# A change to a kernel

A Trainium2 kernel in raw Bass for eight cores. Each change is traced through the code before it is run; then its result is given, and at the end why.

## The inputs

From the reference program:

~~~python
kernel_name = 'mk_adaln_d1_jaxref_1024_7c2897'
def setup_inputs(seed: int = 0):
    np.random.seed(seed)
    _w = jnp.asarray
    def _L0_attn_setup():
        import jax, jax.numpy as jnp
        import numpy as np
        B, L, D = (4, 4096, 1024)
        NEG_BIG = -1e+30
        def log_g(x):
            return jnp.where(x >= 0.0, jnp.log(jax.nn.relu(x) + 0.5), -jax.nn.softplus(-x))
        key = jax.random.key(seed)
        ks = jax.random.split(key, 4)
        std = np.sqrt(2.0 / D)
        x = jax.random.normal(ks[0], (B, L, D), dtype=jnp.float32)
        W_f = jax.random.normal(ks[1], (D, D), dtype=jnp.float32) * std
        W_i = jax.random.normal(ks[2], (D, D), dtype=jnp.float32) * std
        W_h = jax.random.normal(ks[3], (D, D), dtype=jnp.float32) * std
        b_f = jnp.zeros((D,), dtype=jnp.float32)
        b_i = jnp.zeros((D,), dtype=jnp.float32)
        b_h = jnp.zeros((D,), dtype=jnp.float32)
        return {'x': x, 'W_f': W_f, 'b_f': b_f, 'W_i': W_i, 'b_i': b_i, 'W_h': W_h, 'b_h': b_h}
    _L0_attn_in = _L0_attn_setup()
    def _L0_ffn_setup():
        import jax, jax.numpy as jnp
        import numpy as np
        QB = 127.0
        EPS = 1e-05
        def _ste(x, q):
            return x + jax.lax.stop_gradient(q - x)
        def bitlinear(x, W, b):
            w_scale = jnp.clip(jnp.mean(jnp.abs(W)), EPS, None)
            Wq = _ste(W, jnp.clip(jnp.round(W / w_scale), -1.0, 1.0) * w_scale)
            x_scale = jnp.clip(jnp.max(jnp.abs(x), axis=-1, keepdims=True), EPS, None)
            xq = _ste(x, jnp.clip(jnp.round(x * (QB / x_scale)), -QB - 1.0, QB) * (x_scale / QB))
            return jnp.einsum('bnd,hd->bnh', xq, Wq) + b
        key = jax.random.key(seed)
        k0, k1, k2 = jax.random.split(key, 3)
        B, N, D = (8, 4096, 1024)
        H = int(D * 4.0)
        x = jax.random.normal(k0, (B, N, D), dtype=jnp.float32)
        W1 = jax.random.normal(k1, (H, D), dtype=jnp.float32) * 0.02
        b1 = jnp.zeros((H,), dtype=jnp.float32)
        W2 = jax.random.normal(k2, (D, H), dtype=jnp.float32) * 0.02
        b2 = jnp.zeros((D,), dtype=jnp.float32)
        return {'x': x, 'W1': W1, 'b1': b1, 'W2': W2, 'b2': b2}
    _L0_ffn_in = _L0_ffn_setup()
    _L0_c = _w((lambda *s: np.random.randn(*s).astype(np.float32) * 0.05)(8, 1024))
    _L0_wmod = _w((lambda *s: np.random.randn(*s).astype(np.float32) * 0.05)(1024, 6 * 1024) * (1024 ** -0.5))
    _d = {
        "L0_attn_x": _L0_attn_in["x"],
        "L0_attn_W_f": _L0_attn_in["W_f"],
        "L0_attn_b_f": _L0_attn_in["b_f"],
        "L0_attn_W_i": _L0_attn_in["W_i"],
        "L0_attn_b_i": _L0_attn_in["b_i"],
        "L0_attn_W_h": _L0_attn_in["W_h"],
        "L0_attn_b_h": _L0_attn_in["b_h"],
        "L0_ffn_W1": _L0_ffn_in["W1"],
        "L0_ffn_b1": _L0_ffn_in["b1"],
        "L0_ffn_W2": _L0_ffn_in["W2"],
        "L0_ffn_b2": _L0_ffn_in["b2"],
        "L0_c": _L0_c,
        "L0_wmod": _L0_wmod,
    }
    _x0 = _d["L0_attn_x"]
    _d["L0_attn_x"] = jax.random.normal(jax.random.fold_in(jax.random.key(seed), 1), (8, 2048, 1024), dtype=_x0.dtype)
    del _x0
    return _d
~~~

## The kernel

This version passes the check below. Parts that the changes do not touch are left out, as marked.

~~~python
import numpy as np
import concourse.bass as bass
import concourse.mybir as mybir
from concourse.bass_utils import run_bass_kernel_spmd
F32 = mybir.dt.float32
BF16 = mybir.dt.bfloat16
F16 = mybir.dt.float16
FP8 = mybir.dt.float8e4
U16 = mybir.dt.uint16
AF = mybir.ActivationFunctionType
ALU = mybir.AluOpType
AX = mybir.AxisListType
B, L, D, HID = 8, 2048, 1024, 4096
KC = D // 128
HC = HID // 128
NT = 512
# ... lines 17 to 22 stand in the diff
MAGIC = 12582912.0
class Count:
    def __init__(self):
        self.n = 0
# ... lines 27 to 43 stand in the diff
        jobs += [("mod", 40 + i), ("abs", 1, 20 + i)]
    jobs += [("abs", 1, i) for i in range(28, 32)]
    jobs += [("tern", 1, i) for i in range(32)]
    return jobs
# ... lines 48 to 53 stand in the diff
        return nc.dram_tensor(name, shape, dt, kind="ExternalInput").ap()
    xL = din("xL", [T, 128, KC * NT])
    cpack = din("cpack", [128, 68])
    idn = din("idn", [128, 128])
    wmx = din("wmx", [KC, 128, 3 * 1024])
    w1T = din("w1T", [HC, 128, 1024])
    w2T = din("w2T", [HC, 128, 1024])
    wmodC = din("wmodC", [48, 128, 1024])
    cB = din("cB", [128, 1024])
    out_img = nc.dram_tensor("out_img", [KC, 128, L], F32, kind="ExternalOutput").ap()
    w2qd = nc.dram_tensor("w2qd", [KC, 128, HC * 128], FP8, kind="Internal").ap()
    def sb(name, shape, dt):
        return nc.alloc_sbuf_tensor(name, shape, dt).ap()
    X = sb("X", [128, T * KC * NT], BF16)
    HS = [sb("HS0", [128, KC * NT], BF16), sb("HS1", [128, KC * NT], BF16)]
    W1Q = sb("W1Q", [128, HC * 1024], FP8)
# ... lines 70 to 72 left out
    IDF = sb("IDF", [128, 128], F32)
    IDB = sb("IDB", [128, 128], BF16)
    ONB = sb("ONB", [128, 128], BF16)
    ONF = sb("ONF", [128, 128], F32)
    MB = sb("MB", [128, NT], BF16)
    RB = sb("RB", [128, NT], BF16)
    MSQ = sb("MSQ", [128, NT], F32)
    B127 = sb("B127", [128, NT], BF16)
# ... lines 81 to 99 stand in the diff
    WSV = sb("WSV", [128, 2], F32)
    WSI = sb("WSI", [128, 2], F32)
    STM = sb("STM", [128, 4], F32)
    STR = sb("STR", [128, 4], F32)
# ... lines 104 to 110 stand in the diff
    CBC = W1Q[:, 20 * 1024:24 * 1024].bitcast(F32)
# ... lines 112 to 137 stand in the diff
    sCN = sem("consts")
    sON = sem("ones")
    sX = [sem("x_tile%d" % t) for t in range(T)]
    sMW = [sem("mw%d" % e) for e in range(KC)]
# ... lines 142 to 146 left out
    sA = sem("act_chain")
    sSil = sem("silu_c")
# ... lines 149 to 155 stand in the diff
    sVr = sem("ln_var")
    sRs = sem("ln_rstd")
    sNa = sem("ln_norm_dve")
# ... lines 159 to 171 stand in the diff
    sTm = sem("tern_round")
    sTq = sem("tern_sign")
# ... lines 174 to 176 left out
    sDg = sem("scale_diag")
    sBc = sem("scale_bc")
    sBv = sem("scale_evac")
    sXq = sem("x_quant")
# ... lines 181 to 187 left out
    def xt(t, k=None, n=1):
        o = t * KC * NT
        if k is None:
            return X[:, o:o + KC * NT]
        return X[:, o + k * NT:o + (k + n) * NT]
    def ch(buf, k, n=1):
        return buf[:, k * NT:(k + n) * NT]
    def wide(ap, n):
        return ap.rearrange("p (n c) -> p n c", n=n)
    def rep(ap, n):
        return ap.unsqueeze(1).to_broadcast([128, n, NT])
    def slot(s):
        return MODC[:, s * 8:(s + 1) * 8]
    def ring_slot(n):
        return RG[n % RING]
    def ring_wait(E, n):
        E.wait_ge(sRing[n % RING], 16 * (n // RING + 1))
    def item_abs(m, i):
        return job_index("abs", m, i)
    def item_tern(m, i):
        return job_index("tern", m, i)
    def wait_ring_free(E, n):
# ... lines 210 to 212 left out
        job = JOBS[p]
        if job[0] == "mod":
            E.wait_ge(sMod, job[1] + 1)
# ... lines 216 to 222 stand in the diff
            return wmodC[job[1]]
        return (w1T if job[1] == 0 else w2T)[job[2]]
    def sync_program(E):
        def load_item(n):
            wait_ring_free(E, n)
            E.dma_start(out=ring_slot(n), in_=job_source(n)).then_inc(sRing[n % RING], 16)
# ... lines 229 to 233 left out
        def load_w2q(n):
            d = n % KC
# ... lines 236 to 243 stand in the diff
                load_item(t2 + 4 * d + i)
            if d >= 2:
# ... lines 246 to 255 left out
        E.wait_ge(sOD[0], 16 * (T * KC // 2))
        E.wait_ge(sOD[1], 16 * (T * KC // 2))
    def gpsimd_program(E):
# ... lines 259 to 274 stand in the diff
            E.wait_ge(sWsc, m + 1)
            E.tensor_scalar(ring_slot(n), ring_slot(n), WSI[:, m:m + 1], MAGIC,
                            ALU.mult, ALU.add).then_inc(sTm, 1)
# ... lines 278 to 286 left out
                store_w2q(d - 1)
        store_w2q(KC - 1)
# ... lines 289 to 338 stand in the diff
                E.wait_ge(sTq, 2 * p + 2)
            if p == 0:
# ... lines 341 to 348 left out
        def ffn2_group(t, d):
# ... lines 350 to 358 left out
            for kc in range(HC):
                if d == 0 and kc % 4 == 0:
                    E.wait_ge(sHq, 8 * t + kc // 4 + 1)
                i = E.matmul(PS[4 + n % 2][:, :], W2S[n % 2][:, kc * 128:(kc + 1) * 128],
                             ch(H1[t % 2], kc), start=(kc == 0), stop=(kc == HC - 1))
            i.then_inc(sF2, 1)
# ... lines 365 to 402 stand in the diff
            if p == 1:
                E.wait_ge(sBv, 1)
                E.wait_ge(sX2, 16)
                stats(5, xt(1))
            if p == 11:
                E.wait_ge(sMn, 6)
                E.wait_ge(sVr, 6)
# ... lines 410 to 412 left out
        for p in range(NP):
            ffn1_pair(1, p)
            if p == 3:
                E.wait_ge(sBv, 2)
# ... lines 417 to 419 left out
            if p == 13:
                E.wait_ge(sBv, 3)
                E.wait_ge(sX2, 24)
# ... lines 423 to 425 left out
        for t in range(T):
            for d in range(KC):
# ... lines 428 to 432 left out
                if t < 2 and d == 2:
                    E.wait_ge(sVr, 7 + t)
                    scale_bcast(3 + 2 * t)
                if t < 2 and d == 4:
                    E.wait_ge(sBv, 4 + 2 * t)
# ... lines 438 to 440 left out
                if t == 2 and d == 0:
                    E.wait_ge(sBv, 7)
# ... lines 443 to 445 left out
            if t < 2:
                for p in range(NP):
                    ffn1_pair(t + 2, p)
                    if t == 0 and p == 12:
                        E.wait_ge(sBv, 5)
                        E.wait_ge(sX2, 32)
                        stats(7, xt(3))
    def scalar_program(E):
# ... lines 454 to 460 stand in the diff
            slot_sq = SQ if n < 5 else HS[(n % 4) % 2]
            if 1 <= n < 5:
                E.wait_ge(sSt, n)
            E.activation(ch(slot_sq, 4 * half, 4), src, AF.Square).then_inc(sSq, 1)
        def mean(n):
# ... lines 466 to 500 stand in the diff
            E.activation(ring_slot(n), ring_slot(n), AF.Abs,
                         accum_out=ABS[m][:, i:i + 1]).then_inc(sAbA, 1)
        def tern_sign(m, i):
            n = item_tern(m, i)
            E.wait_ge(sTm, 32 * m + i + 1)
            if m == 0:
                if i == 20:
                    E.wait_ge(sCb, 1)
                dst = W1Q[:, i * 1024:(i + 1) * 1024]
            else:
                d = i // 4
                if i == 0:
                    E.wait_ge(sMod, 48)
                dst = W2S[d % 2][:, (i % 4) * 1024:(i % 4 + 1) * 1024]
                if i % 4 == 0:
                    E.wait_ge(sX2, 32)
                    if d >= 2:
                        E.wait_ge(sF2, d - 1)
                        E.wait_ge(sWs[d % 2], 16 * (d // 2))
            E.activation(dst, ring_slot(n), AF.Sign, bias=-MAGIC,
# ... lines 521 to 528 stand in the diff
                E.wait_ge(sX2, 32)
            if p == 0 and t >= 2:
                E.wait_ge(sF2, 8 * (t - 1))
            E.wait_ge(sE1, g + 1)
            for c in range(2):
                hc = 2 * p + c
                E.activation(ch(H1[t % 2], hc), ch(ET[g % 2], c), AF.Gelu,
                             bias=B1V[:, hc:hc + 1]).then_inc(sGe, 1)
        E.wait_ge(sX[0], 16)
        squares(0, 0, xt(0, 0, 4))
        squares(0, 1, xt(0, 4, 4))
        mean(0)
# ... lines 541 to 585 stand in the diff
                for r in range(2):
                    tern_sign(0, n_tern)
# ... lines 588 to 597 left out
        n_abs = 8
# ... lines 599 to 631 left out
    def vector_program(E):
        q_ = Count()
        def small(i):
            i.then_inc(sV, q_.up())
        def settle():
            E.wait_ge(sV, q_.n)
# ... lines 638 to 655 stand in the diff
            E.wait_ge(sRs, n + 1)
            small(E.tensor_tensor(wide(ch(buf, 4 * half, 4), 4), wide(src, 4), rep(MB, 4),
                                  ALU.subtract))
        def norm_mul(n, half, last):
            buf = HS[(n % 4) % 2]
            settle()
            i = E.tensor_tensor(wide(ch(buf, 4 * half, 4), 4), wide(ch(buf, 4 * half, 4), 4),
                                rep(RB, 4), ALU.mult)
            if last:
                i.then_inc(sNa, 1)
            else:
                small(i)
        def affine(n, k, mul, add, done):
            c = ch(HS[(n % 4) % 2], k)
            E.tensor_scalar(c, c, mul[:, k:k + 1], add[:, k:k + 1], ALU.mult,
                            ALU.add).then_inc(done, 1)
        def sign_floor(dst, src, extra):
            small(E.tensor_scalar(dst[:], src, 0.0, 2.0, ALU.is_ge, ALU.mult))
            small(E.tensor_scalar(TMPa[:], src, -1.0, None, ALU.mult))
            settle()
            small(E.tensor_scalar(dst[:], dst[:], -1.0, extra, ALU.add, ALU.mult))
            small(E.tensor_tensor(TMPa[:], TMPa[:], src, ALU.max))
# ... lines 678 to 725 stand in the diff
            if m == 1:
                small(E.tensor_scalar(GBW[:], GB[:], WSV[:, 1:2], None, ALU.mult))
                settle()
        mc_ = Count()
        def combine(c, mx):
            settle()
            if c >= 1:
                E.wait_ge(sTp, c)
                E.wait_ge(sBc, c)
            E.tensor_tensor(MC, mx[:, 0:NT], mx[:, NT:2 * NT], ALU.max).then_inc(sMc, mc_.up())
        def scales(c, m):
# ... lines 737 to 743 stand in the diff
            small(E.reciprocal(STR[:], STM[:]))
            settle()
# ... lines 746 to 749 left out
                                  VB[:].unsqueeze(2).to_broadcast([128, 4, 128]), ALU.mult))
            settle()
# ... lines 752 to 758 stand in the diff
            c = wide(ch(buf, k, 4), 4)
            c16 = wide(ch(buf, k, 4).bitcast(F16), 4)
            small(E.tensor_tensor(c16, c, rep(B127, 4), ALU.mult))
            settle()
            E.tensor_scalar(c, c16, MAGIC, -MAGIC, ALU.add, ALU.add).then_inc(done, 1)
        def h2_norm(n, half):
            t = n - 4
            norm_sub(n, half, xt(t, 4 * half, 4))
            norm_mul(n, half, half == 1)
            if half == 0:
                settle()
            else:
                E.wait_ge(sNa, n + 1)
            for k in range(4 * half, 4 * half + 4):
                affine(n, k, CB1, slot(3), sH2)
# ... lines 774 to 776 left out
        def h2_max(n):
            buf = HS[(n % 4) % 2]
            tmp = SQ[:, 0:2 * NT] if n == 4 else AB
            E.wait_ge(sH2, 8 * (n - 3))
            E.wait_ge(sMc, mc_.n)
            settle()
            magnitude(LMX[:], ch(buf, 0, 2))
            for k in (2, 4, 6):
                settle()
                magnitude(tmp, ch(buf, k, 2))
                settle()
                small(E.tensor_tensor(LMX[:], LMX[:], tmp, ALU.max))
        def x_quant(t, c):
            E.wait_ge(sBv, c + 1)
            quant(HS[t % 2], 0, sXq)
            quant(HS[t % 2], 4, sXq)
# ... lines 793 to 800 stand in the diff
                            rep(BS1[t % 2], 2), ALU.mult).then_inc(sE1, 1)
# ... lines 802 to 812 left out
        def h_quant(t, c, k):
            if k == 0:
                E.wait_ge(sBv, c + 1)
            quant(H1[t % 2], 4 * k, sHq)
        def out_evac(t, d):
# ... lines 818 to 822 left out
            E.scalar_tensor_tensor(o, PS[4 + n % 2][:, :], GBW[:, d:d + 1], BS2[t % 2][:],
                                   ALU.mult, ALU.mult).then_inc(sO1, 1)
# ... lines 825 to 873 stand in the diff
        settle()
# ... lines 875 to 975 stand in the diff
                h2_norm(5, 0)
# ... lines 977 to 988 left out
        for p in range(NP):
# ... lines 990 to 992 left out
            if p == 12:
                E.wait_ge(sMod, 48)
# ... lines 995 to 1060 left out
def kernel(L0_attn_x, L0_attn_W_f, L0_attn_b_f, L0_attn_W_i, L0_attn_b_i,
# ... lines 1062 to 1072 left out
    b1 = np.asarray(L0_ffn_b1, dtype=np.float32)
# ... lines 1074 to 1079 left out
    mix = [lay_lhsT(W, KC, KC) for W in (W_f, W_i, W_h)]
# ... lines 1081 to 1113 left out
~~~

## The check

Each version is built for the chip and then run in the instruction-level simulator with its race detector on. The run must end, and the outputs must be finite and agree with the reference within bounds. A version can fail by a data race, a semaphore race, a deadlock, NaN or inf, wrong values, a read of memory that it has not written, or a refusal by the build. The simulator fills memory that was never written with NaN and refuses most reads of bytes that still belong to an earlier tile.

## Change 1, to the kernel above

~~~diff
--- before.py
+++ after.py
@@ -17,6 +17,7 @@
 T = L // NT
 NP = HC // 2
 RING = 5
+PRE = 15
 EPS_LN = 1e-5
 EPS_Q = 1e-5
 QB = 127.0
@@ -27,17 +28,19 @@
     def up(self):
         self.n += 1
         return 1
+ABS_PLAN = {2: "dmaaaammdm", 3: "maaadmmdmd", 4: "dmaaaammdm", 5: "maaadmmdmd", 6: "daaaaddd"}
+ABS_KIND = "".join(c for h in range(2, 7) for c in ABS_PLAN[h] if c != "m")
 def stream_jobs():
-    jobs = [("mod", j) for j in range(24)]
-    n = 0
-    for half, cnt in enumerate((7, 7, 7, 7)):
-        mods = [("mod", 24 + 4 * half + i) for i in range(4)]
-        for i in range(cnt):
-            jobs.append(("abs", 0, n))
-            n += 1
-            if i % 2 == 0:
-                jobs.append(mods.pop(0))
-    jobs += [("abs", 0, i) for i in range(28, 32)]
+    jobs = [("mod", j) for j in range(PRE, 24)]
+    n, m = 0, 24
+    for half in range(2, 7):
+        for c in ABS_PLAN[half]:
+            if c == "m":
+                jobs.append(("mod", m))
+                m += 1
+            else:
+                jobs.append(("abs", 0, n))
+                n += 1
     jobs += [("tern", 0, i) for i in range(32)]
     jobs += [("abs", 1, i) for i in range(20)]
     for i in range(8):
@@ -48,6 +51,25 @@
 JOBS = stream_jobs()
 def job_index(kind, *args):
     return JOBS.index((kind,) + args)
+def bank_users():
+    users = [("st", 0, 0), ("st", 0, 1)]
+    for q in range(4 * 2 * T):
+        users += [("mix", q, gi) for gi in range(3)]
+        t, e = q // 8, q % 8
+        if e == (5 if t == 0 else 4) and t < 3:
+            users += [("st", t + 1, 0), ("st", t + 1, 1)]
+        if q == 8 * 2 + 5:
+            users += [("st", 4, 0), ("st", 4, 1)]
+        if q == 8 * 3 + 3:
+            users += [("abs",)]
+        if q == 8 * 3 + 6:
+            users += [("tp",)]
+        if q == 8 * 3 + 7:
+            users += [("bc", 0), ("bc", 1)]
+    return users
+USERS = bank_users()
+def bank_pos(*user):
+    return USERS.index(user)
 def build_nc():
     nc = bass.Bass("TRN2", target_bir_lowering=False)
     def din(name, shape, dt=F32):
@@ -81,19 +103,17 @@
     BS1a = sb("BS1a", [128, NT], F32)
     SX = sb("SX", [128, 4 * NT], F32)
     LMX = sb("LMX", [128, 2 * NT], BF16)
-    GA2 = sb("GA2", [128, KC], F32)
     MODC = sb("MODC", [128, 48], F32)
     CA1 = sb("CA1", [128, KC], F32)
     CB1 = sb("CB1", [128, KC], F32)
-    GA4 = sb("GA4", [128, KC], F32)
+    GAN = sb("GAN", [128, KC], F32)
     GB = sb("GB", [128, KC], F32)
     GBW = sb("GBW", [128, KC], F32)
     B2G = sb("B2G", [128, KC], F32)
     TMPa = sb("TMPa", [128, KC], F32)
     NBF = sb("NBF", [128, KC], F32)
     NBI = sb("NBI", [128, KC], F32)
-    BHH = sb("BHH", [128, KC], F32)
-    BH2 = sb("BH2", [128, KC], F32)
+    BHP = sb("BHP", [128, KC], F32)
     KL = sb("KL", [128, KC], F32)
     ABS = [sb("ABS1", [128, HC], F32), sb("ABS2", [128, HC], F32)]
     ASUM = sb("ASUM", [128, 2], F32)
@@ -104,7 +124,6 @@
     VB = sb("VB", [128, 4], BF16)
     BS1 = [BS1a, SX[:, 0:NT]]
     BS2 = [SX[:, NT:2 * NT], SX[:, 2 * NT:3 * NT]]
-    DGF = SX[:, 3 * NT:4 * NT]
     MC = MSQ[:, 0:256].bitcast(BF16)
     DGB = MSQ[:, 256:512].bitcast(BF16)
     SQ = W1Q[:, 24 * 1024:32 * 1024].bitcast(BF16)
@@ -112,26 +131,24 @@
     def kib(a, b):
         return R[:, a * 512:b * 512]
     def mw(e):
-        base = {5: 72, 6: 32, 7: 38}.get(e, 6 * e)
-        return kib(base, base + 6)
-    TT = [kib(30, 31), kib(31, 32)]
-    GP = [kib(44 + 2 * i, 46 + 2 * i).bitcast(F32) for i in range(6)]
-    GP.append(kib(78, 80).bitcast(F32))
-    NG = len(GP)
-    S = [SX[:], kib(56, 64).bitcast(F32)]
-    AE, BE = kib(64, 68), kib(68, 72)
-    LB = kib(80, 88).bitcast(F32)
+        return kib(6 * e, 6 * e + 6)
+    G = [kib(48, 56).bitcast(F32), kib(56, 64).bitcast(F32)]
+    S = [kib(64, 72).bitcast(F32), SX[:]]
+    LT = [kib(72, 80).bitcast(F32), kib(80, 88).bitcast(F32)]
+    PRM = [W1Q[:, i * 4096:(i + 1) * 4096].bitcast(F32) for i in range(5)]
+    PRM += [kib(48 + 4 * i, 52 + 4 * i).bitcast(F32) for i in range(10)]
     H1 = [kib(0, 32), kib(32, 64)]
     ET = [kib(64, 68).bitcast(F32), kib(68, 72).bitcast(F32)]
     MX, AB = kib(72, 74), kib(74, 76)
     OT = [kib(76, 78).bitcast(F32), kib(78, 80).bitcast(F32)]
     W2S = [kib(80, 84).bitcast(FP8), kib(84, 88).bitcast(FP8)]
     CBG = kib(80, 84).bitcast(F32)
+    DGF = [kib(72, 74).bitcast(F32)] + [SX[:, 3 * NT:4 * NT]] * 7
     PSALL = nc.alloc_psum_tensor("PS", [128, 8 * NT], F32).ap()
     PS = [PSALL[:, i * NT:(i + 1) * NT] for i in range(8)]
     BFV, BIV, BHV = CPF[:, 0:8], CPF[:, 8:16], CPF[:, 16:24]
     B1V, B2V = CPF[:, 24:56], CPF[:, 56:64]
-    for col, val in ((64, EPS_LN), (65, 1.0), (66, -MAGIC), (67, 0.0)):
+    for col, val in ((64, EPS_LN), (65, -0.5), (66, -MAGIC), (67, 0.0)):
         nc.const_aps.register(F32, val, CPF[:, col:col + 1])
     def sem(name):
         return nc.alloc_semaphore(name)
@@ -149,7 +166,7 @@
     sCb = sem("c_copied")
     sMod = sem("mod_done")
     sGa = sem("ga_done")
-    sDb = sem("wh_doubled")
+    sPr = [sem("early_mod%d" % i) for i in range(PRE)]
     sSq = sem("ln_squares")
     sSt = sem("ln_stats")
     sMn = sem("ln_mean")
@@ -159,13 +176,11 @@
     sHh = sem("h_ready")
     sMix = sem("mix_mm")
     sEvA = sem("mix_evac_act")
-    sG = sem("gate_g")
-    sLn = sem("gate_ln")
     sD = sem("gate_diff")
-    sTh = sem("gate_tanh")
-    sVv = sem("gate_v")
+    sTh = sem("gate_sigmoid")
     sX2 = sem("x2")
     sAbA = sem("abs_act")
+    sAbD = sem("abs_dve")
     sAsum = sem("abs_sum")
     sAmm = sem("abs_mm")
     sWsc = sem("w_scale")
@@ -216,7 +231,31 @@
         elif job[0] == "tern":
             E.wait_ge(sTq, 32 * job[1] + job[2] + 1)
         else:
-            E.wait_ge(sAbA, 32 * job[1] + job[2] + 1)
+            wait_abs(E, job[1], job[2])
+    def wait_abs(E, m, i):
+        if m == 1:
+            E.wait_ge(sAbA, ABS_KIND.count("a") + i + 1)
+        elif ABS_KIND[i] == "a":
+            E.wait_ge(sAbA, ABS_KIND[:i + 1].count("a"))
+        else:
+            E.wait_ge(sAbD, ABS_KIND[:i + 1].count("d"))
+    def bank(*user):
+        return PS[bank_pos(*user) % 8]
+    def wait_bank_free(E, *user):
+        pos = bank_pos(*user) - 8
+        if pos < 0:
+            return
+        u = USERS[pos]
+        if u[0] == "mix":
+            E.wait_ge(sEvA, 3 * u[1] + u[2] + 1)
+        elif u[0] == "st" and u[2] == 0:
+            E.wait_ge(sMn, u[1] + 1)
+        elif u[0] == "st":
+            E.wait_ge(sVr, u[1] + 1)
+        elif u[0] == "abs":
+            E.wait_ge(sWsc, 1)
+        elif u[0] == "tp":
+            E.wait_ge(sDg, 1)
     def job_source(n):
         job = JOBS[n]
         if job[0] == "mod":
@@ -236,8 +275,13 @@
             E.wait_ge(sF2, n - 1)
             E.wait_ge(sWs[d % 2], 16 * (KC // 2))
             E.dma_start(out=W2S[n % 2], in_=w2qd[d]).then_inc(sWl[n % 2], 16)
+        E.dma_start(out=CBC, in_=cB).then_inc(sCN, 16)
+        for j in range(PRE):
+            E.dma_start(out=PRM[j], in_=wmodC[j]).then_inc(sPr[j], 16)
         t2 = item_tern(1, 0)
         for n in range(t2):
+            if JOBS[n] == ("mod", 16):
+                E.wait_ge(sMW[5], 16)
             load_item(n)
         for d in range(KC):
             for i in range(4):
@@ -259,16 +303,20 @@
         E.dma_start(out=wide(xt(0), KC), in_=wide(xL[0], KC)).then_inc(sX[0], 16)
         E.memset(ONB[:], 1.0)
         E.memset(ONF[:], 1.0).then_inc(sON, 1)
-        for e in range(2):
+        E.wait_ge(sPr[5], 16)
+        E.dma_start(out=mw(0), in_=wmx[0]).then_inc(sMW[0], 16)
+        E.wait_ge(sPr[10], 16)
+        E.dma_start(out=mw(1), in_=wmx[1]).then_inc(sMW[1], 16)
+        E.wait_ge(sPr[14], 16)
+        for e in range(2, 4):
             E.dma_start(out=mw(e), in_=wmx[e]).then_inc(sMW[e], 16)
         E.dma_start(out=wide(xt(1), KC), in_=wide(xL[1], KC)).then_inc(sX[1], 16)
-        for e in range(2, 4):
-            E.dma_start(out=mw(e), in_=wmx[e]).then_inc(sMW[e], 16)
         for e in range(4, KC):
             E.dma_start(out=mw(e), in_=wmx[e]).then_inc(sMW[e], 16)
-        for t in (2, 3):
-            E.wait_ge(sMix, 8 * t - 12)
-            E.dma_start(out=wide(xt(t), KC), in_=wide(xL[t], KC)).then_inc(sX[t], 16)
+        E.wait_ge(sMod, 24)
+        E.dma_start(out=wide(xt(2), KC), in_=wide(xL[2], KC)).then_inc(sX[2], 16)
+        E.wait_ge(sMix, 3 * 12)
+        E.dma_start(out=wide(xt(3), KC), in_=wide(xL[3], KC)).then_inc(sX[3], 16)
         def tern_round(m, i):
             n = item_tern(m, i)
             ring_wait(E, n)
@@ -289,50 +337,64 @@
     def tensor_program(E):
         def stats(n, src):
             slot_sq = SQ if n < 5 else HS[(n % 4) % 2]
+            b0, b1 = (bank("st", n, 0), bank("st", n, 1)) if n < 5 else (PS[6], PS[7])
+            if n < 5:
+                wait_bank_free(E, "st", n, 0)
             for k in range(KC):
-                E.matmul(PS[6][:, :], ONB[:], ch(src, k), start=(k == 0), stop=(k == KC - 1))
+                E.matmul(b0[:, :], ONB[:], ch(src, k), start=(k == 0), stop=(k == KC - 1))
+            if n < 5:
+                wait_bank_free(E, "st", n, 1)
             E.wait_ge(sSq, 2 * n + 2)
             for k in range(KC):
-                i = E.matmul(PS[7][:, :], ONB[:], ch(slot_sq, k), start=(k == 0),
+                i = E.matmul(b1[:, :], ONB[:], ch(slot_sq, k), start=(k == 0),
                              stop=(k == KC - 1))
             i.then_inc(sSt, 1)
         def abs_sum(m):
+            b = bank("abs") if m == 0 else PS[6]
+            if m == 0:
+                wait_bank_free(E, "abs")
             E.wait_ge(sAsum, m + 1)
-            E.matmul(PS[6][:, 0:1], ONF[:], ASUM[:, m:m + 1], start=True,
+            E.matmul(b[:, 0:1], ONF[:], ASUM[:, m:m + 1], start=True,
                      stop=True).then_inc(sAmm, 1)
         def max_transposes(c):
+            t = bank("tp") if c == 0 else PS[6]
+            if c == 0:
+                wait_bank_free(E, "tp")
             E.wait_ge(sMc, c + 1)
             for b in range(4):
-                i = E.matmul(PS[6][:, b * 128:(b + 1) * 128], MC[:, b * 128:(b + 1) * 128],
+                i = E.matmul(t[:, b * 128:(b + 1) * 128], MC[:, b * 128:(b + 1) * 128],
                              IDB[:], start=True, stop=True)
             i.then_inc(sTp, 1)
         def scale_bcast(c):
+            b0, b1 = (bank("bc", 0), bank("bc", 1)) if c == 0 else (PS[6], PS[7])
+            if c == 0:
+                wait_bank_free(E, "bc", 0)
+                wait_bank_free(E, "bc", 1)
             E.wait_ge(sDg, c + 1)
-            E.matmul(PS[6][:, :], ONB[:], DGB[:], start=True, stop=True)
-            E.matmul(PS[7][:, :], ONF[:], DGF[:], start=True, stop=True).then_inc(sBc, 1)
+            E.matmul(b0[:, :], ONB[:], DGB[:], start=True, stop=True)
+            E.matmul(b1[:, :], ONF[:], DGF[c][:], start=True, stop=True).then_inc(sBc, 1)
         def mix_group(q):
             t, e = q // 8, q % 8
-            if e == 0:
-                E.wait_ge(sHh, 8 * (t + 1))
             if t == 0:
-                E.wait_ge(sDb, e + 1)
-            if q >= 2:
-                E.wait_ge(sEvA, q - 1)
-                E.wait_ge(sG, q - 1)
+                E.wait_ge(sMW[e], 16)
             for gi in range(3):
+                wait_bank_free(E, "mix", q, gi)
+                b = bank("mix", q, gi)
                 for k in range(KC):
-                    i = E.matmul(PS[3 * (q % 2) + gi][:, :],
+                    if e == 0 and gi == 0:
+                        E.wait_ge(sHh, 8 * t + k + 1)
+                    i = E.matmul(b[:, :],
                                  mw(e)[:, gi * 1024 + k * 128:gi * 1024 + (k + 1) * 128],
                                  ch(HS[t % 2], k), start=(k == 0), stop=(k == KC - 1))
-            i.then_inc(sMix, 1)
+                i.then_inc(sMix, 1)
         def ffn1_pair(t, p):
             g = NP * t + p
             bank = 2 * (g % 3)
             if g >= 3:
                 E.wait_ge(sE1, g - 2)
             else:
-                E.wait_ge(sEvA, 32)
-                E.wait_ge(sG, 32)
+                E.wait_ge(sEvA, 96)
+                E.wait_ge(sBv, 1)
             if bank == 4 and t >= 2:
                 E.wait_ge(sO1, 8 * (t - 1))
             if t == 0:
@@ -365,38 +427,18 @@
         E.wait_ge(sON, 1)
         E.wait_ge(sX[0], 16)
         stats(0, xt(0))
-        for q in range(4):
+        for q in range(8 * T):
+            t, e = q // 8, q % 8
             mix_group(q)
-        E.wait_ge(sX[1], 16)
-        E.wait_ge(sMn, 1)
-        E.wait_ge(sVr, 1)
-        stats(1, xt(1))
-        for q in range(4, 8):
-            mix_group(q)
-        for t in (1, 2):
-            for q in range(8 * t, 8 * t + 3):
-                mix_group(q)
-            E.wait_ge(sX[t + 1], 16)
-            E.wait_ge(sMn, t + 1)
-            E.wait_ge(sVr, t + 1)
-            stats(t + 1, xt(t + 1))
-            for q in range(8 * t + 3, 8 * t + 8):
-                mix_group(q)
-        mix_group(24)
-        mix_group(25)
-        E.wait_ge(sMn, 4)
-        E.wait_ge(sVr, 4)
-        E.wait_ge(sX2, 8)
-        stats(4, xt(0))
-        for q in range(26, 28):
-            mix_group(q)
-        E.wait_ge(sMn, 5)
-        abs_sum(0)
-        for q in range(28, 32):
-            mix_group(q)
-        E.wait_ge(sWsc, 1)
-        E.wait_ge(sVr, 5)
-        max_transposes(0)
+            if e == (5 if t == 0 else 4) and t < 3:
+                stats(t + 1, xt(t + 1))
+            if q == 21:
+                E.wait_ge(sX2, 8)
+                stats(4, xt(0))
+            if q == 27:
+                abs_sum(0)
+            if q == 30:
+                max_transposes(0)
         scale_bcast(0)
         for p in range(NP):
             ffn1_pair(0, p)
@@ -454,7 +496,6 @@
         ca = Count()
         E.dma_start(out=CPF[:], in_=cpack).then_inc(sCN, 16)
         E.dma_start(out=IDF[:], in_=idn).then_inc(sCN, 16)
-        E.dma_start(out=CBC, in_=cB).then_inc(sCN, 16)
         E.wait_ge(sCN, 48)
         E.activation(CBC, CBC, AF.Silu).then_inc(sSil, 1)
         def squares(n, half, src):
@@ -466,35 +507,31 @@
             E.wait_ge(sSt, n + 1)
             if n >= 1:
                 E.wait_ge(sNa, n)
-            E.activation(MB[:], PS[6][:, :], AF.Identity, scale=1.0 / D)
-            E.activation(MSQ[:], PS[6][:, :], AF.Square, scale=1.0 / D).then_inc(sMn, 1)
+            b = bank("st", n, 0) if n < 5 else PS[6]
+            E.activation(MB[:], b[:, :], AF.Identity, scale=1.0 / D)
+            E.activation(MSQ[:], b[:, :], AF.Square, scale=1.0 / D).then_inc(sMn, 1)
         def rstd(n):
             E.wait_ge(sVr, n + 1)
             E.activation(MSQ[:], MSQ[:], AF.Ln, bias=EPS_LN).then_inc(sA, ca.up())
             E.wait_ge(sA, ca.n)
             E.activation(RB[:], MSQ[:], AF.Exp, scale=-0.5).then_inc(sRs, 1)
         def evac(q):
-            e, i = q % 8, q % 4
-            E.wait_ge(sMix, q + 1)
-            if q >= 4 and i == 0:
-                E.wait_ge(sLn, q // 4)
-            E.activation(ch(AE, i), PS[3 * (q % 2)][:, :], AF.Exp, scale=-1.0,
-                         bias=NBF[:, e:e + 1])
-            E.activation(ch(BE, i), PS[3 * (q % 2) + 1][:, :], AF.Exp, scale=-1.0,
-                         bias=NBI[:, e:e + 1])
-            if q >= 2:
-                E.wait_ge(sG, q - 1)
-            E.activation(TT[q % 2], PS[3 * (q % 2) + 2][:, :], AF.Tanh, scale=0.25,
-                         bias=BHH[:, e:e + 1]).then_inc(sEvA, 1)
-        def gate_ln(h):
-            E.wait_ge(sEvA, 4 * (h + 1))
-            if h >= 2:
+            h, e, i = q // 4, q % 8, q % 4
+            if i == 0 and h >= 2:
                 E.wait_ge(sX2, 4 * (h - 1))
-            E.activation(S[h % 2], AE, AF.Ln, bias=1.0)
-            E.activation(LB, BE, AF.Ln, bias=1.0).then_inc(sLn, 1)
-        def gate_tanh(h):
+            E.wait_ge(sMix, 3 * q + 1)
+            E.activation(ch(S[h % 2], i), bank("mix", q, 0)[:, :], AF.Softplus, scale=-1.0,
+                         bias=NBF[:, e:e + 1]).then_inc(sEvA, 1)
+            E.wait_ge(sMix, 3 * q + 2)
+            E.activation(ch(LT[h % 2], i), bank("mix", q, 1)[:, :], AF.Softplus, scale=-1.0,
+                         bias=NBI[:, e:e + 1]).then_inc(sEvA, 1)
+            E.wait_ge(sMix, 3 * q + 3)
+            E.activation(ch(G[h % 2], i), bank("mix", q, 2)[:, :], AF.Identity,
+                         bias=BHP[:, e:e + 1]).then_inc(sEvA, 1)
+        def gate_sig(h):
             E.wait_ge(sD, h + 1)
-            E.activation(S[h % 2], S[h % 2], AF.Tanh, scale=0.5).then_inc(sTh, 1)
+            E.activation(S[h % 2], S[h % 2], AF.Sigmoid, scale=-1.0)
+            E.activation(LT[h % 2], G[h % 2], AF.Sigmoid, bias=-0.5).then_inc(sTh, 1)
         def abs_item(m, i):
             n = item_abs(m, i)
             ring_wait(E, n)
@@ -521,8 +558,9 @@
                          saturate=False).then_inc(sTq, 1)
         def scale_evac(c, bs):
             E.wait_ge(sBc, c + 1)
-            E.activation(B127[:], PS[6][:, :], AF.Identity)
-            E.activation(bs[:], PS[7][:, :], AF.Identity).then_inc(sBv, 1)
+            b0, b1 = (bank("bc", 0), bank("bc", 1)) if c == 0 else (PS[6], PS[7])
+            E.activation(B127[:], b0[:, :], AF.Identity)
+            E.activation(bs[:], b1[:, :], AF.Identity).then_inc(sBv, 1)
         def gelu_pair(t, p):
             g = NP * t + p
             if p == 0 and t == 1:
@@ -541,45 +579,52 @@
         rstd(0)
         n_abs = 0
         n_tern = 0
-        for t in range(T):
-            for s in range(2):
-                h = 2 * t + s
-                for i in range(4):
-                    q = 4 * h + i
-                    evac(q)
-                    if i == 0 and h >= 1:
-                        gate_tanh(h - 1)
-                    half = i - 1 if t == 0 else i
-                    if s == 0 and half in (0, 1):
-                        if half == 0:
-                            if t < 3:
-                                E.wait_ge(sX[t + 1], 16)
-                            else:
-                                E.wait_ge(sX2, 8)
-                        squares(t + 1, half, xt((t + 1) % T, 4 * half, 4))
-                    if t in (1, 2):
-                        for r in range((1, 2, 2, 2)[i]):
+        for h in range(2 * T):
+            t, s = h // 2, h % 2
+            for i in range(4):
+                evac(4 * h + i)
+                if t == 0 and s == 1 and i < 2:
+                    if i == 0:
+                        E.wait_ge(sX[1], 16)
+                    squares(1, i, xt(1, 4 * i, 4))
+                if t in (1, 2) and s == 0 and i in (0, 2):
+                    if i == 0:
+                        E.wait_ge(sX[t + 1], 16)
+                    squares(t + 1, i // 2, xt(t + 1, 2 * i, 4))
+                if h == 5 and i in (0, 2):
+                    if i == 0:
+                        E.wait_ge(sX2, 8)
+                    squares(4, i // 2, xt(0, 2 * i, 4))
+                if i == 1:
+                    if t in (1, 2) and s == 1:
+                        mean(t + 1)
+                        rstd(t + 1)
+                    if h == 6:
+                        rstd(4)
+                    if h >= 1:
+                        gate_sig(h - 1)
+                    if 2 <= h < 7:
+                        for r in range(ABS_PLAN[h].count("a")):
+                            while ABS_KIND[n_abs] != "a":
+                                n_abs += 1
                             abs_item(0, n_abs)
                             n_abs += 1
-                    if t == 3 and s == 0 and i < 2:
-                        for r in range(2):
-                            abs_item(0, n_abs)
-                            n_abs += 1
-                    if t == 3 and s == 1:
-                        for r in range(2):
-                            tern_sign(0, n_tern)
-                            n_tern += 1
-                if s == 0:
-                    mean(t + 1)
-                gate_ln(h)
-                if s == 0:
-                    rstd(t + 1)
-        gate_tanh(7)
-        E.wait_ge(sMix, 32)
+                if h == 5 and i == 3:
+                    mean(4)
+            if h == 1:
+                mean(1)
+                rstd(1)
+        for r in range(4):
+            tern_sign(0, n_tern)
+            n_tern += 1
+        gate_sig(7)
+        scale_evac(0, BS1[0])
+        for r in range(4):
+            tern_sign(0, n_tern)
+            n_tern += 1
         E.wait_ge(sX2, 16)
         squares(5, 0, xt(1, 0, 4))
         squares(5, 1, xt(1, 4, 4))
-        scale_evac(0, BS1[0])
         for p in range(NP):
             gelu_pair(0, p)
             if p < 12:
@@ -638,18 +683,22 @@
         E.wait_ge(sCN, 48)
         small(E.tensor_scalar(NBF[:], BFV, -1.0, None, ALU.mult))
         small(E.tensor_scalar(NBI[:], BIV, -1.0, None, ALU.mult))
-        small(E.tensor_scalar(BH2[:], BHV, 2.0, None, ALU.mult))
-        small(E.tensor_scalar(BHH[:], BHV, 0.5, None, ALU.mult))
+        small(E.tensor_scalar(BHP[:], BHV, 0.5, None, ALU.add))
         small(E.tensor_copy(IDB[:], IDF[:]))
         def mod_col(j):
-            n = job_index("mod", j)
-            ring_wait(E, n)
+            if j < PRE:
+                E.wait_ge(sPr[j], 16)
+                w = PRM[j]
+            else:
+                ring_wait(E, job_index("mod", j))
+                w = ring_slot(job_index("mod", j))
             c = CBG if j >= 40 else CBC
-            E.scalar_tensor_tensor(ring_slot(n)[:], ring_slot(n)[:], 1.0, c, ALU.mult, ALU.mult,
+            E.scalar_tensor_tensor(w[:], w[:], 1.0, c, ALU.mult, ALU.mult,
                                    accum_out=MODC[:, j:j + 1]).then_inc(sMod, 1)
         def var(n):
             E.wait_ge(sMn, n + 1)
-            E.scalar_tensor_tensor(MSQ[:], PS[7][:, :], 1.0 / D, MSQ[:], ALU.mult,
+            b = bank("st", n, 1) if n < 5 else PS[7]
+            E.scalar_tensor_tensor(MSQ[:], b[:, :], 1.0 / D, MSQ[:], ALU.mult,
                                    ALU.subtract).then_inc(sVr, 1)
         def norm_sub(n, half, src):
             buf = HS[(n % 4) % 2]
@@ -678,48 +727,47 @@
             settle()
             small(E.tensor_scalar(TMPa[:], TMPa[:], 0.25, None, ALU.max))
             settle()
-        def gate_g(q):
-            e = q % 8
-            E.wait_ge(sEvA, q + 1)
-            if q >= NG:
-                E.wait_ge(sX2, q - NG + 1)
-            E.scalar_tensor_tensor(GP[q % NG], PS[3 * (q % 2) + 2][:, :], BH2[:, e:e + 1],
-                                   TT[q % 2], ALU.add, ALU.max).then_inc(sG, 1)
         def gate_sub(h):
-            E.wait_ge(sLn, h + 1)
-            E.tensor_tensor(S[h % 2], S[h % 2], LB, ALU.subtract).then_inc(sD, 1)
-        def gate_v(q):
-            g, st = GP[q % NG], ch(S[(q // 4) % 2], q % 4)
-            if q % 4 == 0:
-                E.wait_ge(sTh, q // 4 + 1)
-            E.wait_ge(sG, q + 1)
-            E.scalar_tensor_tensor(g, st, 1.0, g, ALU.add, ALU.mult).then_inc(sVv, 1)
-        def gate_f(h):
-            E.wait_ge(sVv, 4 * (h + 1))
-            small(E.tensor_scalar(S[h % 2], S[h % 2], -0.5, 0.5, ALU.mult, ALU.add))
-        def gate_scan(q):
-            t, e = q // 8, q % 8
-            g = GP[q % NG]
-            if q % 4 == 0:
+            E.wait_ge(sEvA, 12 * (h + 1))
+            E.tensor_tensor(S[h % 2], S[h % 2], LT[h % 2], ALU.subtract).then_inc(sD, 1)
+        def gate_v(h):
+            g = G[h % 2]
+            E.wait_ge(sTh, h + 1)
+            small(E.tensor_tensor(g, g, LT[h % 2], ALU.max))
+            settle()
+            small(E.scalar_tensor_tensor(g, S[h % 2], 1.0, g, ALU.subtract, ALU.mult))
+        def gate_scan(h):
+            t, e = h // 2, 4 * (h % 2)
+            settle()
+            for i in range(4):
+                g = ch(G[h % 2], i)
+                init = 0.0 if t == 0 else KL[:, e + i:e + i + 1]
+                small(E.tensor_tensor_scan(g, ch(S[h % 2], i), g, init, ALU.mult, ALU.add))
+            if t < 3:
                 settle()
-            init = -2.0 if t == 0 else KL[:, e:e + 1]
-            small(E.tensor_tensor_scan(g, ch(S[(q // 4) % 2], q % 4), g, init, ALU.mult, ALU.add))
-        def keep_last(h):
-            settle()
-            for q in range(4 * h, 4 * h + 4):
-                small(E.tensor_copy(KL[:, q % 8:q % 8 + 1], GP[q % NG][:, NT - 1:NT]))
-        def gate_x2a(q):
-            e, g = q % 8, GP[q % NG]
-            small(E.tensor_scalar(g, g, GA4[:, e:e + 1], GA2[:, e:e + 1], ALU.mult, ALU.add))
-        def gate_x2b(q):
-            t, e, g = q // 8, q % 8, GP[q % NG]
-            E.tensor_tensor(xt(t, e), g, xt(t, e), ALU.add).then_inc(sX2, 1)
+                small(E.tensor_copy(KL[:, e:e + 4], wide(G[h % 2], 4)[:, :, NT - 1]))
+        def gate_x2(h):
+            t, e = h // 2, 4 * (h % 2)
+            if h == 0:
+                E.wait_ge(sGa, 1)
+            settle()
+            for i in range(4):
+                x = xt(t, e + i)
+                E.scalar_tensor_tensor(x, ch(G[h % 2], i), GAN[:, e + i:e + i + 1], x, ALU.mult,
+                                       ALU.add).then_inc(sX2, 1)
+        def abs_item(i):
+            n = item_abs(0, i)
+            ring_wait(E, n)
+            E.tensor_reduce(ABS[0][:, i:i + 1], ring_slot(n), AX.X, ALU.add,
+                            apply_absolute_value=True).then_inc(sAbD, 1)
         def abs_total(m):
-            E.wait_ge(sAbA, 32 * (m + 1))
+            wait_abs(E, m, 31)
+            wait_abs(E, m, 28)
             E.tensor_reduce(ASUM[:, m:m + 1], ABS[m][:], AX.X, ALU.add).then_inc(sAsum, 1)
         def w_scale(m):
             E.wait_ge(sAmm, m + 1)
-            small(E.tensor_scalar(WSV[:, m:m + 1], PS[6][:, 0:1], 1.0 / (HID * D), EPS_Q,
+            b = bank("abs") if m == 0 else PS[6]
+            small(E.tensor_scalar(WSV[:, m:m + 1], b[:, 0:1], 1.0 / (HID * D), EPS_Q,
                                   ALU.mult, ALU.max))
             settle()
             E.reciprocal(WSI[:, m:m + 1], WSV[:, m:m + 1]).then_inc(sWsc, 1)
@@ -737,7 +785,8 @@
             E.wait_ge(sTp, c + 1)
             if c >= 1:
                 E.wait_ge(sBc, c)
-            small(E.tensor_reduce(STM[:], wide(PS[6], 4), AX.X, ALU.max))
+            b = bank("tp") if c == 0 else PS[6]
+            small(E.tensor_reduce(STM[:], wide(b, 4), AX.X, ALU.max))
             settle()
             small(E.tensor_scalar(STM[:], STM[:], EPS_Q, None, ALU.max))
             settle()
@@ -752,7 +801,7 @@
             if m == 0:
                 small(E.tensor_scalar(STR[:], STR[:], WSV[:, 0:1], None, ALU.mult))
                 settle()
-            E.tensor_tensor(wide(DGF, 4), IDF[:].unsqueeze(1).to_broadcast([128, 4, 128]),
+            E.tensor_tensor(wide(DGF[c], 4), IDF[:].unsqueeze(1).to_broadcast([128, 4, 128]),
                             STR[:].unsqueeze(2).to_broadcast([128, 4, 128]),
                             ALU.mult).then_inc(sDg, 1)
         def quant(buf, k, done):
@@ -793,8 +842,6 @@
         def ffn1_evac(t, p):
             g = NP * t + p
             E.wait_ge(sF1, g + 1)
-            if g == 0:
-                E.wait_ge(sLn, 8)
             if g >= 2:
                 E.wait_ge(sGe, 2 * (g - 1))
             E.tensor_tensor(wide(ET[g % 2], 2), wide(PSALL[:, 1024 * (g % 3):1024 * (g % 3) + 1024], 2),
@@ -825,49 +872,38 @@
             E.wait_ge(sO1, n + 1)
             E.scalar_tensor_tensor(o, xt(t, d), B2G[:, d:d + 1], o, ALU.add,
                                    ALU.add).then_inc(sO2, 1)
-        def dbl(e):
-            E.wait_ge(sMW[e], 16)
-            w = mw(e)[:, 2048:3072]
-            E.tensor_scalar(w, w, 2.0, None, ALU.mult).then_inc(sDb, 1)
-        def chain(h, step):
-            q = 4 * h
-            if step == 0:
-                gate_sub(h)
-            elif step == 1:
-                for i in range(4):
-                    gate_v(q + i)
-            elif step == 2:
-                gate_f(h)
-                gate_scan(q)
-                gate_scan(q + 1)
-            elif step == 3:
-                gate_scan(q + 2)
-                gate_scan(q + 3)
-                keep_last(h)
-                if h == 0:
-                    E.wait_ge(sGa, 1)
-                settle()
-                gate_x2a(q)
-                gate_x2a(q + 1)
-                settle()
-                gate_x2b(q)
-                gate_x2b(q + 1)
-            else:
-                gate_x2a(q + 2)
-                gate_x2a(q + 3)
-                settle()
-                gate_x2b(q + 2)
-                gate_x2b(q + 3)
+        def plan(h, lo, hi):
+            d = sum(ABS_PLAN[k].count("a") + ABS_PLAN[k].count("d") for k in range(2, h))
+            m = 24 + sum(ABS_PLAN[k].count("m") for k in range(2, h))
+            for n, c in enumerate(ABS_PLAN[h]):
+                if c == "m":
+                    if lo <= n < hi:
+                        mod_col(m)
+                    m += 1
+                else:
+                    if c == "d" and lo <= n < hi:
+                        abs_item(d)
+                    d += 1
+        def ln1_norm(n):
+            for half in range(2):
+                norm_sub(n, half, xt(n, 4 * half, 4))
+                norm_mul(n, half, half == 1)
+                if half == 0:
+                    settle()
+                else:
+                    E.wait_ge(sNa, n + 1)
+                for k in range(4 * half, 4 * half + 4):
+                    affine(n, k, CA1, slot(0), sHh)
         E.wait_ge(sSil, 1)
-        for j in range(4):
+        for j in range(6):
             mod_col(j)
         var(0)
-        for j in range(4, 8):
+        for j in range(6, 9):
             mod_col(j)
         for half in range(2):
             norm_sub(0, half, xt(0, 4 * half, 4))
             norm_mul(0, half, half == 1)
-        for j in range(8, 16):
+        for j in range(9, 16):
             mod_col(j)
         E.wait_ge(sMod, 16)
         small(E.tensor_scalar(CA1[:], slot(1), 1.0, None, ALU.add))
@@ -875,101 +911,71 @@
         E.wait_ge(sNa, 1)
         for k in range(KC):
             affine(0, k, CA1, slot(0), sHh)
-        dbl(0)
-        dbl(1)
-        n_mod = 16
-        for t in range(T):
-            for s in range(2):
-                h = 2 * t + s
-                q = 4 * h
-                if h >= 1:
-                    chain(h - 1, 0)
-                gate_g(q)
-                if t == 0 and s == 0:
-                    dbl(2)
-                if t == 0 and s == 1:
-                    dbl(6)
-                    mod_col(20)
-                    mod_col(21)
-                if h >= 1:
-                    chain(h - 1, 1)
-                if t in (1, 2):
-                    mod_col(16 + 4 * h)
-                gate_g(q + 1)
-                if t == 0 and s == 0:
-                    dbl(3)
-                if t == 0 and s == 1:
-                    dbl(7)
-                    mod_col(22)
-                    mod_col(23)
-                    E.wait_ge(sMod, 24)
-                    sign_floor(GA4, slot(2), 0.25)
-                    small(E.tensor_tensor(GA4[:], GA4[:], TMPa[:], ALU.mult))
-                    settle()
-                    E.tensor_scalar(GA2[:], GA4[:], 2.0, None, ALU.mult).then_inc(sGa, 1)
-                if h >= 1:
-                    chain(h - 1, 2)
-                if t in (1, 2):
-                    mod_col(17 + 4 * h)
-                if t < 3 and s == 1:
-                    norm_sub(t + 1, 0, xt(t + 1, 0, 4))
-                    norm_mul(t + 1, 0, False)
-                if t == 3 and s == 1:
-                    h2_norm(4, 0)
-                gate_g(q + 2)
-                if t == 0 and s == 0:
-                    dbl(4)
-                    mod_col(16)
-                    mod_col(17)
-                if h >= 1:
-                    chain(h - 1, 3)
-                if t in (1, 2):
-                    mod_col(18 + 4 * h)
-                if t < 3 and s == 1:
-                    norm_sub(t + 1, 1, xt(t + 1, 4, 4))
-                    norm_mul(t + 1, 1, True)
-                if t == 3 and s == 0:
-                    abs_total(0)
-                if t == 3 and s == 1:
-                    h2_norm(4, 1)
-                gate_g(q + 3)
-                if s == 0:
+        for h in range(1, 2 * T):
+            t, s = h // 2, h % 2
+            gate_sub(h - 1)
+            if h == 1:
+                gate_v(0)
+                gate_scan(0)
+                var(1)
+                for j in range(16, 20):
+                    mod_col(j)
+                ln1_norm(1)
+                for j in range(20, 24):
+                    mod_col(j)
+                E.wait_ge(sMod, 24)
+                sign_floor(GAN, slot(2), -1.0)
+                E.tensor_tensor(GAN[:], GAN[:], TMPa[:], ALU.mult).then_inc(sGa, 1)
+                gate_x2(0)
+            elif h < 6:
+                if s == 1:
                     var(t + 1)
-                if t == 0 and s == 0:
-                    dbl(5)
-                    mod_col(18)
-                    mod_col(19)
-                if t < 3 and s == 1:
-                    E.wait_ge(sNa, t + 2)
-                    for k in range(KC):
-                        affine(t + 1, k, CA1, slot(0), sHh)
-                if h >= 1:
-                    chain(h - 1, 4)
-                if t in (1, 2):
-                    mod_col(19 + 4 * h)
-                if t == 3 and s == 0:
-                    w_scale(0)
-                if t == 2 and s == 1:
+                    plan(h, 0, 1)
+                    ln1_norm(t + 1)
+                else:
+                    plan(h, 0, 2)
+                gate_v(h - 1)
+                plan(h, 2, 8)
+                gate_scan(h - 1)
+                plan(h, 8, 10)
+                gate_x2(h - 1)
+                if h == 5:
                     E.wait_ge(sMod, 40)
                     small(E.tensor_scalar(CB1[:], slot(4), 1.0, None, ALU.add))
                     settle()
-                if t == 3 and s == 1:
-                    h2_max(4)
-                    combine(0, LMX)
-        chain(7, 0)
-        scales(0, 0)
-        chain(7, 1)
-        x_quant(0, 0)
-        chain(7, 2)
-        chain(7, 3)
-        chain(7, 4)
-        E.tensor_copy(CBG, CBC).then_inc(sCb, 1)
+            elif h == 6:
+                var(4)
+                plan(6, 0, 1)
+                h2_norm(4, 0)
+                h2_norm(4, 1)
+                gate_v(5)
+                plan(6, 1, 8)
+                abs_total(0)
+                gate_scan(5)
+                gate_x2(5)
+            else:
+                h2_max(4)
+                w_scale(0)
+                combine(0, LMX)
+                gate_v(6)
+                scales(0, 0)
+                x_quant(0, 0)
+        gate_sub(7)
+        gate_scan(6)
+        gate_x2(6)
         for p in range(NP):
             if p >= 1:
                 h_mag(0, p - 1)
             ffn1_evac(0, p)
             if p >= 1:
                 h_max(0, p - 1)
+            if p == 0:
+                gate_v(7)
+            if p == 1:
+                gate_scan(7)
+            if p == 2:
+                gate_x2(7)
+                E.tensor_copy(CBG, CBC).then_inc(sCb, 1)
             if p == 4:
                 var(5)
             if p == 6:
~~~

### Trace

1. The hunks, in order.
 - Plan: `PRE = 15`, `ABS_PLAN`, a new `stream_jobs` on the 5-slot ring, `bank_users` (one position per PSUM use, bank = position % 8).
 - Buffers: GA2, GA4, BHH, BH2 give way to GAN, BHP. `mw(e)` is `kib(6e, 6e+6)`. G, S, LT, PRM and `DGF` (a list) are laid over R, W1Q, SX. Constant column 65 goes from 1.0 to -0.5.
 - Semaphores: sPr[15] and sAbD are added; sDb, sG, sLn, sVv go. sMix and sEvA now count 3 per group.
 - Sync: cB and 15 early wmodC loads. GpSimd: new load order and waits.
 - Tensor: banks by position, and the loop loses its sX, sMn, sVr waits.
 - Scalar: Softplus/Sigmoid gates, `gate_sig`, new tail with `gate_sig(7)` and `scale_evac(0, ...)`.
 - Vector: DVE `abs_item`, new gate functions, new h loop, new tail.

2. Plan counts. m is 4+4+4+4+0 = 16, so mods 24..39. a is 4+3+4+3+4 = 18 and d is 2+3+2+3+4 = 14, which makes 32 abs items. Both match their consumers, and mods 0..14 come through PRM.

3. Space overlaps. PRM 0..4 fill W1Q bytes 0..20480, and CBC starts at 20480. PRM 5..14 fill kib 48..88, and mw fills 0..48. Are PRM tiles overwritten by evac into G, S[0], LT before they are read? Evac waits sMix, mix waits sHh, and the affine follows `E.wait_ge(sMod, 16)`. Closed. DGF[0] is kib 72..74, inside LT[0], whose last reader is the first instruction of `gate_v(6)`; that is settled before `scales(0, 0)`. CBG overlaps LT[1], last read in `gate_v(7)` at p = 0; the copy is at p = 2 after settles. Closed.

4. Bank positions. st0 is 0,1; mix 0..5 take 2..19; st1 takes 20,21; mix 6..12 take 22..42; st2 takes 43,44; st3 takes 69,70; st4 takes 74,75; abs is 94; tp is 104; mix 31 takes 105..107; bc takes 108,109. The tensor loop issues in this order. Position 102 (mix 30, gi 1) waits for abs at 94 through `sWsc >= 1`. The first ffn1 pair uses banks 0,1 after sEvA 96 and sBv 1; tp's bank 0 is read before sDg, which precedes sBv. Closed.

5. Removed waits on sX. Does `stats(1, xt(1))` read X tile 1 before its DMA lands? Its first eight matmuls precede `E.wait_ge(sSq, ...)`. The bank wait is on position 12, mix q3 gi 1, so sEvA >= 11. Scalar waits `sX[1]` only after evac(4). The earlier `sMW[5]` wait concerns a later DMA of the same gpsimd queue. So no wait on `sX[1]` itself stands ahead of this read. In practice X tile 1 is queued before two more weight loads, so a conflict in time is unlikely, and how the detector treats one queue is not stated. This is a possible race. For stats(2) the bank wait is on evac(10), after Scalar's sX[2] wait; for stats(3) on evac(18), after sX[3]. Those close.

6. Constant column 65. `gate_sig` uses `bias=-0.5`, the value now registered for CPF column 65, which is filled from host `cpack`. The host fill is left out and has no hunk; the old registration required 1.0 there. This is a suspicion of wrong values.

7. Buffer reuse in the gates. Evac of h waits `sX2 >= 4*(h-1)`, met by gate_x2(h-2), which Vector runs in its iteration h-1. That iteration needs gate_sig(h-2), issued by Scalar in iteration h-1 at i = 1, before evac of h. For h = 2: gate_x2(0) in Vector's h = 1 needs sTh 1, given by Scalar at h = 1, i = 1; var(1) needs mean(1) at the end of Scalar's h = 1. No cycle. For h = 5: mean(3) at i = 1 needs stats(3) after q20, whose squares come in h = 4; mean(4) at i = 3 needs sNa 4 from ln1_norm(3), which needs rstd(3) at i = 1. Closed. For h = 6: Tensor halts in abs_sum(0) after q27 until abs_total; Vector gets there using gate_sig(5) and Scalar's abs items, both at i = 1. Closed.

8. The tail, Vector h = 7. The order is gate_sub(6), h2_max(4), w_scale(0), combine(0), gate_v(6), scales(0, 0), `x_quant(0, 0)`; after the loop comes `gate_sub(7)`. `x_quant` starts with `E.wait_ge(sBv, c + 1)`, so sBv >= 1. The `gate_sub` calls inside the loop are h-1 = 0..6, so sD stands at 7 when x_quant waits.

9. The tail, Scalar. After evac(31) come four tern_signs, then `gate_sig(7)`, then `scale_evac(0, BS1[0])`. `gate_sig(7)` begins with `E.wait_ge(sD, h + 1)`, so sD >= 8. Only `gate_sub` increments sD, and its eighth call is gate_sub(7).
 sBv is incremented only by `scale_evac`, on its second activation, and the first such call stands behind gate_sig(7). Question: can either side pass? Vector waits sBv >= 1 before gate_sub(7). Scalar waits sD >= 8 before scale_evac(0). Each queue is in order, so neither passes.

10. Is that point reached? gate_v(6) needs sTh 7 from gate_sig(6) at Scalar h = 7, i = 1; its sD 7 comes from gate_sub(6). w_scale frees abs for mix 30; sMc lets max_transposes(0) run; sTp lets scales(0, 0) run; sDg lets scale_bcast(0) run. The four tern_signs need sTm, which follows sWsc. All arrive, so Vector stops at x_quant(0, 0) and Scalar at gate_sig(7). In the old code `chain(7, 0)`, holding gate_sub(7), came before `x_quant(0, 0)`; the diff moved it behind.

11. Remaining places. ffn1_pair(0, 0) also waits `sBv >= 1`, so Tensor stops too. HS reuse: norm of tile 2 follows gate_sub(2) with sEvA 36, past mix 7; h2_norm(4) follows gate_sub(5) with sEvA 72, past mix 23. Closed.

12. Weighing. The cycle sBv / sD between Scalar and Vector is certain on every schedule, and no output is compared before it. The X tile 1 read is a possible race, earlier in time but dependent on how queue order is judged. The column-65 constant, if it matters, would only show in values. The forecast is a hang at the end of the mix phase.

Verdict before the run: it deadlocks (chance of passing: 3 in 100).

### Result

The version deadlocked.

~~~text
DeadlockException: Deadlock detected!
simulate(): machine quiescent with 5 timeline(s) still parked — deadlock:
  Core 0: PE waits for ACT, ACT waits for PE.
  Core 0: PE is stuck at I-3501 (EventSemaphore, just before kernel.py:349): ln_squares (Sem146) is 9 and must be >= 10. ACT I-2245 (Activation, kernel.py:505) would add 1, but comes 7 instructions after I-2238, where ACT is stuck; 6 more instructions would add to it.
  Core 0: ACT is stuck at I-2238 (EventSemaphore, just before kernel.py:523): mix_mm (Sem153) is 66 and must be >= 67. PE I-3518 (Matmult, kernel.py:386) would add 1, but comes 17 instructions after I-3501, where PE is stuck; 29 more instructions would add to it.
  Core 0: DVE is stuck at I-812 (EventSemaphore, just before kernel.py:732): mix_evac_act (Sem154) is 66 and must be >= 72. ACT I-2239 (Activation, kernel.py:523) would add 1, but comes 1 instruction after I-2238, where ACT is stuck; 29 more instructions would add to it.
  Core 0: PL is stuck at I-6197 (EventSemaphore, just before kernel.py:324): ring2 (Sem116) is 176 and must be >= 192. SP I-173 (DMACopy, kernel.py:267) would add 16, but comes 7 instructions after I-166, where SP is stuck; 20 more instructions would add to it.
  Core 0: SP is stuck at I-166 (EventSemaphore, just before kernel.py:267): abs_dve (Sem159) is 10 and must be >= 11. DVE I-817 (TensorReduce, kernel.py:761) would add 1, but comes 5 instructions after I-812, where DVE is stuck; 3 more instructions would add to it.
~~~

## Trying a fix

PE has 9 of 10 on ln_squares: `stats(4)`, issued after group 21, needs both halves. At h == 5 ACT issues `squares(4, 1)` at i == 2, behind `evac(22)`, which needs mix_mm 3*22+1 = 67. Groups 0 to 21 give 66, and group 22 follows `stats(4)`. The line `if h == 5 and i in (0, 2):` set this off; the second half must precede `evac(22)`, without moving bank positions. The other `squares` calls come in time. DVE, SP and PL only follow. Behind it stand three suspects: step 9's sBv/sD cycle, cured by `gate_sub(7)` before `x_quant(0, 0)`; step 5's tile 1 read, which a sX wait settles; and step 6's column 65, likely still host-filled with 1.0, which a write of -0.5 settles.

~~~diff
--- before.py
+++ after.py
@@ -432,4 +432,5 @@
             mix_group(q)
             if e == (5 if t == 0 else 4) and t < 3:
+                E.wait_ge(sX[t + 1], 16)
                 stats(t + 1, xt(t + 1))
             if q == 21:
@@ -592,8 +593,8 @@
                         E.wait_ge(sX[t + 1], 16)
                     squares(t + 1, i // 2, xt(t + 1, 2 * i, 4))
-                if h == 5 and i in (0, 2):
+                if h == 5 and i in (0, 1):
                     if i == 0:
                         E.wait_ge(sX2, 8)
-                    squares(4, i // 2, xt(0, 2 * i, 4))
+                    squares(4, i, xt(0, 4 * i, 4))
                 if i == 1:
                     if t in (1, 2) and s == 1:
@@ -685,4 +686,5 @@
         small(E.tensor_scalar(NBI[:], BIV, -1.0, None, ALU.mult))
         small(E.tensor_scalar(BHP[:], BHV, 0.5, None, ALU.add))
+        small(E.tensor_scalar(CPF[:, 65:66], CPF[:, 64:65], 0.0, -0.5, ALU.mult, ALU.add))
         small(E.tensor_copy(IDB[:], IDF[:]))
         def mod_col(j):
@@ -960,6 +962,6 @@
                 gate_v(6)
                 scales(0, 0)
+                gate_sub(7)
                 x_quant(0, 0)
-        gate_sub(7)
         gate_scan(6)
         gate_x2(6)
~~~

Both halves of `squares(4, ...)` now follow only `evac(20)` and `evac(21)`, so `stats(4)` can end. `gate_sub(7)` waits for sEvA 96, which needs `combine(0, LMX)` and sWsc, both issued earlier, so `gate_sig(7)` and `scale_evac` proceed. The sX waits depend on loads that never wait for these statistics. The column write lands before the first `gate_sig`. The main remaining risk is a race or a count in left-out lines of the later phases. Chance of passing: 77 in 100.

The patched version passed the check.

The run confirms that the four hunks together pass (the patched version was not run on a chip). No hunk was tested alone, and "likely still host-filled with 1.0" guesses at left-out lines. In "loads that never wait for these statistics", tile 2's load does wait for `stats(1)`, since sMod 24 comes behind `var(1)`, and tile 3's load is queued behind it. No load waits for the statistics that stand behind its own sX wait, so no cycle forms. The patch cures the reported cycle by issuing `squares(4, 1)` one evac earlier. The sBv/sD cycle could also be cut by `scale_evac(0, BS1[0])` before `gate_sig(7)`.

## Why change 1 failed

The rule, from the code and the message, is that a wait blocks everything behind it on its in-order stream. Before the change `stats(4, xt(0))` stood after `mix_group(25)`, and the two squares stood behind `evac(24)` and `evac(25)`, so neither needed a group queued after the statistics. The Trainium skill's page on debugging hangs names unsatisfiable semaphore waits as a cause, so a chip would hang too (not run).

The trace in hindsight. The forecast of a deadlock was right, but by a wrong cause: the step that decided it, 9, describes a cycle that this run never reached.

Step 7, "For h = 5 ... Closed", is false: mean(4) was tested for sNa, but the second squares of `stats(4)` was never placed against evac(22).
Step 10, "All arrive, so Vector stops at x_quant(0, 0)", is false: Vector stopped earlier, in gate_sub(5).
Step 11, "so Tensor stops too" at ffn1_pair(0, 0), is false for the same reason: Tensor stopped in stats(4).
Step 12, "certain on every schedule" and "a hang at the end of the mix phase", is false: the hang came after 22 of 32 groups, and it keeps every schedule from reaching the sBv/sD cycle.

The sBv/sD cycle does stand in the failing text (no run reached it). The patched version lacks it, since `gate_sub(7)` precedes `x_quant(0, 0)`.

The patched version also adds a wait for step 5's read and a write for step 6's column 65. Its pass does not show that either was a fault.

To carry over. When a wait, or a call that satisfies one, is moved on its engine, list for each wait the last producer call and the loop trip that issues it. Then check that nothing ahead of that call on its engine needs, directly or through another engine, work queued behind the wait.
